# Reordering of the tensor engine's and scalar engine's work within a step of the second attention pass, with the matching semaphore waits moved

A Trainium2 kernel in raw Bass, reviewed for correctness before it was run.

## The reference

~~~python
import numpy as np
import jax
import jax.numpy as jnp
def _softmax(x, axis=-1):
    return jax.nn.softmax(x, axis=axis)
def _gelu(x):
    return jax.nn.gelu(x, approximate=True)
def _silu(x):
    return jax.nn.silu(x)
def _sigmoid(x):
    return jax.nn.sigmoid(x)
def _layernorm(x, axis=-1, eps=1e-05):
    m = jnp.mean(x, axis=axis, keepdims=True)
    v = jnp.var(x, axis=axis, keepdims=True)
    return (x - m) / jnp.sqrt(v + eps)
def _scatter_add(tgt, idx, src, axis=0):
    return tgt.at[idx].add(src)
def _segment_sum(src, seg, n):
    return jax.ops.segment_sum(src, seg, n)
kernel_name = 'mk_flamingo_gated_d2_seqx_r4_d2bd43'
def setup_inputs(seed: int=0):
    np.random.seed(seed)
    _w = jnp.asarray
    def _rec_inputs():
        import jax
        import jax.numpy as jnp
        _rk = jax.random.key(seed)
        x = -0.0002928 + 1 * jax.random.normal(jax.random.fold_in(_rk, 1), (128, 128, 256), jnp.float32)
        _lenS = 128 - jax.random.randint(jax.random.fold_in(_rk, 7), (128,), 0, max(1, 128 // 4) + 1, jnp.int32)
        _lenS2 = 128 - jax.random.randint(jax.random.fold_in(_rk, 8), (128,), 0, max(1, 128 // 4) + 1, jnp.int32)
        _ctx_1024P = jax.random.normal(jax.random.fold_in(_rk, 11), (128, 16, 256), jnp.float32)
        _ctx_1024c = jax.random.dirichlet(jax.random.fold_in(_rk, 511), 0.3 * jnp.ones((16,), jnp.float32), (128, 128))
        _ctx_1024t = jnp.einsum('bsk,bkd->bsd', _ctx_1024c, _ctx_1024P)
        _ctx_1024t = _ctx_1024t * jax.lax.rsqrt(jnp.mean(jnp.square(_ctx_1024t)) + 1e-12) * 0.953939
        ctx_1024 = -1.39393e-06 + 0.999914 * (_ctx_1024t + 0.3 * jax.random.normal(jax.random.fold_in(_rk, 611), (128, 128, 256), jnp.float32))
        _validS = jnp.arange(128)[None, :] < _lenS[:, None]
        _validS2 = jnp.arange(128)[None, :] < _lenS2[:, None]
        _causal = jnp.tril(jnp.ones((128, 128), dtype=bool))
        mask_BxSxS2_ik1 = jnp.where(jnp.broadcast_to(_validS2[:, None, :], (128, 128, 128)), 1, 0).astype(jnp.int32)
        _g = jax.random.normal(jax.random.fold_in(_rk, 9001), (2, 2), jnp.float32)
        _g = jnp.sign(_g) * jnp.maximum(jnp.abs(_g), 1.0) + (_g == 0) * 1.0
        g_xattn = _g[0]
        g_ffn = _g[1]
        return (x, ctx_1024, mask_BxSxS2_ik1, g_xattn, g_ffn)
    x, ctx_1024, mask_BxSxS2_ik1, g_xattn, g_ffn = _rec_inputs()
    def _L0_xattn_setup():
        import jax, jax.numpy as jnp
        import numpy as np
        HEADS = 16
        key = jax.random.key(seed)
        k1, k2, k3 = jax.random.split(key, 3)
        B, S, D = (2, 512, 256)
        return {'query': jax.random.normal(k1, (B, S, D), dtype=jnp.float32), 'key': jax.random.normal(k2, (B, S, D), dtype=jnp.float32), 'value': jax.random.normal(k3, (B, S, D), dtype=jnp.float32)}
    _L0_xattn_all = _L0_xattn_setup()
    _L0_xattn_in = {k: v for k, v in _L0_xattn_all.items() if k in ()}
    del _L0_xattn_all
    def _L0_ffn_setup():
        import jax, jax.numpy as jnp
        import numpy as np
        FEATURES = 256
        D_IN = 256
        def fp8_gemm_optimized(x, input_scale, kernel, kernel_scale):
            s_in = input_scale[0]
            s_k = kernel_scale[0]
            x_q = (x.astype(jnp.float32) / s_in).astype(jnp.float8_e4m3fn)
            k_q = (kernel.astype(jnp.float32) / s_k).astype(jnp.float8_e4m3fn)
            y = jnp.dot(x_q.astype(jnp.float32), k_q.astype(jnp.float32), preferred_element_type=jnp.float32)
            return y * (s_in * s_k)
        key = jax.random.key(seed)
        kx, kk, kb = jax.random.split(key, 3)
        x = jax.random.normal(kx, (4, 2048, D_IN), dtype=jnp.float32)
        limit = np.sqrt(6.0 / (D_IN + FEATURES)).astype(np.float32)
        kernel = jax.random.uniform(kk, (D_IN, FEATURES), dtype=jnp.float32, minval=-limit, maxval=limit).astype(jnp.bfloat16)
        input_scale = jnp.ones((1,), dtype=jnp.float32)
        kernel_scale = jnp.ones((1,), dtype=jnp.float32)
        bias = jnp.zeros((FEATURES,), dtype=jnp.bfloat16)
        return {'x': x, 'kernel': kernel, 'input_scale': input_scale, 'kernel_scale': kernel_scale, 'bias': bias}
    _L0_ffn_all = _L0_ffn_setup()
    _L0_ffn_in = {k: v for k, v in _L0_ffn_all.items() if k in ('kernel', 'input_scale', 'kernel_scale', 'bias')}
    del _L0_ffn_all
    def _L1_xattn_setup():
        import jax, jax.numpy as jnp
        import numpy as np
        INPUT_DIM = 256
        HEADS = 16
        D_K = INPUT_DIM // HEADS
        B, S = (4, 512)
        key = jax.random.key(seed)
        ks = jax.random.split(key, 12)
        scale = 1.0 / np.sqrt(INPUT_DIM)
        inp = {'q': jax.random.normal(ks[0], (B, S, INPUT_DIM), jnp.float32), 'k': jax.random.normal(ks[1], (B, S, INPUT_DIM), jnp.float32), 'v': jax.random.normal(ks[2], (B, S, INPUT_DIM), jnp.float32), 'mask': jax.random.randint(ks[3], (B, S, S), 0, 2, jnp.int32), 'Wq': jax.random.normal(ks[4], (INPUT_DIM, INPUT_DIM), jnp.float32) * scale, 'bq': jnp.zeros((INPUT_DIM,), jnp.float32), 'Wk': jax.random.normal(ks[5], (INPUT_DIM, INPUT_DIM), jnp.float32) * scale, 'bk': jnp.zeros((INPUT_DIM,), jnp.float32), 'Wv': jax.random.normal(ks[6], (INPUT_DIM, INPUT_DIM), jnp.float32) * scale, 'bv': jnp.zeros((INPUT_DIM,), jnp.float32), 'Wo': jax.random.normal(ks[7], (INPUT_DIM, INPUT_DIM), jnp.float32) * scale, 'bo': jnp.zeros((INPUT_DIM,), jnp.float32)}
        return inp
    _L1_xattn_all = _L1_xattn_setup()
    _L1_xattn_in = {k: v for k, v in _L1_xattn_all.items() if k in ('Wq', 'bq', 'Wk', 'bk', 'Wv', 'bv', 'Wo', 'bo')}
    del _L1_xattn_all
    def _L1_ffn_setup():
        import jax, jax.numpy as jnp
        import numpy as np
        EPS = 1e-05
        THRESHOLD = 0.7
        QMAX = 127.0
        def _fake_quant_act(x):
            scale = jnp.maximum(jnp.max(jnp.abs(x)), 1e-08) / QMAX
            q = jnp.round(jnp.clip(x / scale, -QMAX, QMAX)) * scale
            return x + jax.lax.stop_gradient(q - x)
        def _ternary_quant_weight(w):
            absw = jnp.abs(w)
            delta = THRESHOLD * jnp.mean(absw)
            mask = (absw > delta).astype(w.dtype)
            alpha = jnp.sum(absw * mask) / jnp.maximum(jnp.sum(mask), 1.0)
            wq = alpha * jnp.sign(w) * mask
            return w + jax.lax.stop_gradient(wq - w)
        key = jax.random.key(seed)
        k1, k2 = jax.random.split(key)
        B, S, D_IN, D_OUT = (4, 2048, 256, 256)
        x = jax.random.normal(k1, (B, S, D_IN), dtype=jnp.float32)
        weight = jax.random.normal(k2, (D_OUT, D_IN), dtype=jnp.float32) * np.sqrt(2.0 / D_IN)
        gamma = jnp.ones((D_IN,), dtype=jnp.float32)
        beta = jnp.zeros((D_IN,), dtype=jnp.float32)
        return {'x': x, 'weight': weight, 'gamma': gamma, 'beta': beta}
    _L1_ffn_all = _L1_ffn_setup()
    _L1_ffn_in = {k: v for k, v in _L1_ffn_all.items() if k in ('weight', 'gamma', 'beta')}
    del _L1_ffn_all
    return {'x': x, 'ctx_1024': ctx_1024, 'mask_BxSxS2_ik1': mask_BxSxS2_ik1, 'g_xattn': g_xattn, 'g_ffn': g_ffn, 'L0_ffn_kernel': _L0_ffn_in['kernel'], 'L0_ffn_input_scale': _L0_ffn_in['input_scale'], 'L0_ffn_kernel_scale': _L0_ffn_in['kernel_scale'], 'L0_ffn_bias': _L0_ffn_in['bias'], 'L1_xattn_Wq': _L1_xattn_in['Wq'], 'L1_xattn_bq': _L1_xattn_in['bq'], 'L1_xattn_Wk': _L1_xattn_in['Wk'], 'L1_xattn_bk': _L1_xattn_in['bk'], 'L1_xattn_Wv': _L1_xattn_in['Wv'], 'L1_xattn_bv': _L1_xattn_in['bv'], 'L1_xattn_Wo': _L1_xattn_in['Wo'], 'L1_xattn_bo': _L1_xattn_in['bo'], 'L1_ffn_weight': _L1_ffn_in['weight'], 'L1_ffn_gamma': _L1_ffn_in['gamma'], 'L1_ffn_beta': _L1_ffn_in['beta']}
def reference(x, ctx_1024, mask_BxSxS2_ik1, g_xattn, g_ffn, L0_ffn_kernel, L0_ffn_input_scale, L0_ffn_kernel_scale, L0_ffn_bias, L1_xattn_Wq, L1_xattn_bq, L1_xattn_Wk, L1_xattn_bk, L1_xattn_Wv, L1_xattn_bv, L1_xattn_Wo, L1_xattn_bo, L1_ffn_weight, L1_ffn_gamma, L1_ffn_beta):
    import jax
    import jax.numpy as jnp
    def _L0_xattn_ref(query, key, value):
        import jax, jax.numpy as jnp
        import numpy as np
        HEADS = 16
        B, S, D = query.shape
        H = HEADS
        dh = D // H
        q = query.reshape(B, S, H, dh)
        k = key.reshape(B, S, H, dh)
        v = value.reshape(B, S, H, dh)
        scale = 1.0 / jnp.sqrt(jnp.asarray(dh, dtype=query.dtype))
        scores = jnp.einsum('bqhd,bkhd->bhqk', q, k) * scale
        probs = jax.nn.softmax(scores, axis=-1)
        out = jnp.einsum('bhqk,bkhd->bqhd', probs, v)
        return out.reshape(B, S, D)
    def _L0_ffn_ref(x, kernel, input_scale, kernel_scale, bias):
        import jax, jax.numpy as jnp
        import numpy as np
        FEATURES = 256
        D_IN = 256
        def fp8_gemm_optimized(x, input_scale, kernel, kernel_scale):
            s_in = input_scale[0]
            s_k = kernel_scale[0]
            x_q = (x.astype(jnp.float32) / s_in).astype(jnp.float8_e4m3fn)
            k_q = (kernel.astype(jnp.float32) / s_k).astype(jnp.float8_e4m3fn)
            y = jnp.dot(x_q.astype(jnp.float32), k_q.astype(jnp.float32), preferred_element_type=jnp.float32)
            return y * (s_in * s_k)
        dtype = jnp.bfloat16
        x = x.astype(dtype)
        orig_shape = x.shape
        x2 = x.reshape(-1, x.shape[-1])
        y = fp8_gemm_optimized(x2, input_scale, kernel, kernel_scale)
        y = y.astype(dtype) + bias
        return y.reshape(orig_shape[:-1] + (FEATURES,))
    def _L1_xattn_ref(q, k, v, mask, Wq, bq, Wk, bk, Wv, bv, Wo, bo):
        import jax, jax.numpy as jnp
        import numpy as np
        INPUT_DIM = 256
        HEADS = 16
        D_K = INPUT_DIM // HEADS
        B, S = (4, 512)
        bs = q.shape[0]
        def proj(x, W, b):
            return (x @ W.T + b).reshape(bs, -1, HEADS, D_K).transpose(0, 2, 1, 3)
        qh, kh, vh = (proj(q, Wq, bq), proj(k, Wk, bk), proj(v, Wv, bv))
        scores = jnp.einsum('bhqd,bhkd->bhqk', qh, kh) / jnp.sqrt(jnp.float32(D_K))
        scores = jnp.where(mask[:, None] == 0, jnp.float32(-1000000000.0), scores)
        attn = jax.nn.softmax(scores, axis=-1)
        ctx = jnp.einsum('bhqk,bhkd->bhqd', attn, vh)
        concat = ctx.transpose(0, 2, 1, 3).reshape(bs, -1, INPUT_DIM)
        return concat @ Wo.T + bo
    def _L1_ffn_ref(x, weight, gamma, beta):
        import jax, jax.numpy as jnp
        import numpy as np
        EPS = 1e-05
        THRESHOLD = 0.7
        QMAX = 127.0
        def _fake_quant_act(x):
            scale = jnp.maximum(jnp.max(jnp.abs(x)), 1e-08) / QMAX
            q = jnp.round(jnp.clip(x / scale, -QMAX, QMAX)) * scale
            return x + jax.lax.stop_gradient(q - x)
        def _ternary_quant_weight(w):
            absw = jnp.abs(w)
            delta = THRESHOLD * jnp.mean(absw)
            mask = (absw > delta).astype(w.dtype)
            alpha = jnp.sum(absw * mask) / jnp.maximum(jnp.sum(mask), 1.0)
            wq = alpha * jnp.sign(w) * mask
            return w + jax.lax.stop_gradient(wq - w)
        mu = jnp.mean(x, axis=-1, keepdims=True)
        var = jnp.mean(jnp.square(x - mu), axis=-1, keepdims=True)
        xn = (x - mu) * jax.lax.rsqrt(var + EPS) * gamma + beta
        xq = _fake_quant_act(xn)
        wq = _ternary_quant_weight(weight)
        return jnp.einsum('bsi,oi->bso', xq, wq)
    x = x + jnp.tanh(g_xattn[0]) * _L0_xattn_ref(_layernorm(x, axis=-1), ctx_1024, ctx_1024)
    x = x + jnp.tanh(g_ffn[0]) * _L0_ffn_ref(_layernorm(x, axis=-1), L0_ffn_kernel, L0_ffn_input_scale, L0_ffn_kernel_scale, L0_ffn_bias)
    x = x + jnp.tanh(g_xattn[1]) * _L1_xattn_ref(_layernorm(x, axis=-1), ctx_1024, ctx_1024, mask_BxSxS2_ik1, L1_xattn_Wq, L1_xattn_bq, L1_xattn_Wk, L1_xattn_bk, L1_xattn_Wv, L1_xattn_bv, L1_xattn_Wo, L1_xattn_bo)
    x = x + jnp.tanh(g_ffn[1]) * _L1_ffn_ref(_layernorm(x, axis=-1), L1_ffn_weight, L1_ffn_gamma, L1_ffn_beta)
    return x
_drawn_inputs = setup_inputs
def setup_inputs(seed=0):
    import zlib
    import numpy as np
    out = dict(_drawn_inputs(seed))
    spreads = {'g_ffn': (-1.0, 0.2),
     'L0_ffn_bias': (0.0, 0.1),
     'L1_xattn_bq': (0.0, 0.515),
     'L1_xattn_bk': (0.0, 0.8),
     'L1_xattn_bv': (0.0, 0.1),
     'L1_xattn_bo': (0.0, 0.1),
     'L1_ffn_gamma': (1.0, 0.2),
     'L1_ffn_beta': (0.0, 0.1)}
    factors = {}
    for name, (base, spread) in spreads.items():
        noise = np.random.default_rng([zlib.crc32(name.encode()), seed]).standard_normal(out[name].shape)
        drawn = base * np.exp(spread * noise) if base else spread * noise
        out[name] = jnp.asarray(drawn.astype(out[name].dtype))
    for name, factor in factors.items():
        out[name] = (out[name] * factor).astype(out[name].dtype)
    return out
~~~

## The kernel before

This version passed the check below.

Parts that the change does not touch are left out, as marked.

~~~python
from contextlib import ExitStack
import concourse.bass as bass
from concourse import mybir
FP32 = mybir.dt.float32
BF16 = mybir.dt.bfloat16
I32 = mybir.dt.int32
U32 = mybir.dt.uint32
ALU = mybir.AluOpType
ACT = mybir.ActivationFunctionType
AX = mybir.AxisListType
P = 128
D = 256
H = 16
DH = D // H
G = 4
HG = H // G
DC = D // P
VW = DH + 1
RING = 4
UNROLL = 2 * RING
EPS = 1e-5
SCALE = float(DH) ** -0.5
MASKED = -float(2 ** 100)
ROUND = 1.5 * 2.0 ** 23
# ... lines 25 to 29 left out
EXPONENT = 0x7F800000
QMAX = 127.0
THRESHOLD = 0.7
def build(nc, x, ctx, mask, g_xattn, g_ffn, f8_kernel, in_scale, kernel_scale, f8_bias,
          wq, bq, wk, bk, wv, bv, wo, bo, w_tern, gamma, beta, out):
    NB = x.shape[0]
# ... lines 36 to 42 left out
    with stack:
        def sb(name, shape, dt):
            return stack.enter_context(nc.sbuf_tensor(name, shape, dt))
        def ps(name, shape, dt):
            return stack.enter_context(nc.psum_tensor(name, shape, dt))
        def sem(name):
            return stack.enter_context(nc.semaphore(name))
        X = sb("X", [P, NB * D], FP32)
        identf = sb("identf", [P, P], FP32)
        ident = sb("ident", [P, P], BF16)
        gate = sb("gate", [P, 4], FP32)
# ... lines 54 to 70 left out
        U = [sb(f"U{n}", [P, 4, P], FP32)[:, :, :] for n in range(RING)]
        UM = [sb(f"UM{n}", [P, 4, 2, P], FP32)[:, :, :, :] for n in range(RING)]
# ... lines 73 to 78 left out
        a_ctx = [t.rearrange("p c t -> p (c t)") for t in ctx_T]
        a_xn = [sb(f"xn{n}", [P, D], FP32)[:, :] for n in range(2)]
        V = [sb(f"V{n}", [P, H, VW], FP32) for n in range(RING)]
        sh = sb("sh", [P, 4 * P], BF16)[:, :]
# ... lines 83 to 91 left out
        rden = sb("rden", [P, H], FP32)
        attn = sb("attn", [P, D], FP32)
        ff_xy = sb("ff_xy", [P, 2, D], BF16)
        a_y = [sb(f"ff_y{n}", [P, 2, D], BF16)[:, :, :] for n in range(2)]
# ... lines 96 to 123 left out
        bank_exp = [exp_pair[:, n, :, :] for n in range(2)]
        bank_t = [ps(f"bank_t{n}", [P, 512], FP32) for n in range(2)]
        bank_o = ps("bank_o", [P, 512], FP32)
        bank_m = ps("bank_m", [P, 512], FP32)
        bank_tb = [b[:, :].bitcast(BF16) for b in bank_t]
        bank_y = [b.rearrange("p h t -> p (h t)") for b in bank_max + bank_exp]
        bank_x = [b[:, :] for b in (*bank_t, bank_o, bank_m)]
        scratch = UM[0][:, :, :, :].rearrange("p c e t -> p (c e t)")
        scratch2 = UM[1][:, :, :, :].rearrange("p c e t -> p (c e t)")
# ... lines 133 to 135 left out
        CONSTS = 19
# ... lines 137 to 192 left out
        b_n2_used = sem("b_n2_used")
        b_xn_made = sem("b_xn_made")
        b_in_Td = sem("b_in_Td")
        b_in_out = sem("b_in_out")
        b_qk_proj = sem("b_qk_proj")
        b_qk_made = sem("b_qk_made")
        b_masked = sem("b_masked")
        b_mask_made = sem("b_mask_made")
        b_v_proj = sem("b_v_proj")
        b_v_out = sem("b_v_out")
        b_max_seeded = sem("b_max_seeded")
        b_max_scores = sem("b_max_scores")
# ... lines 205 to 211 left out
        b_attn_back = sem("b_attn_back")
        b_attn_normed = sem("b_attn_normed")
        b_cn_Td = sem("b_cn_Td")
        b_cn_out = sem("b_cn_out")
        b_y_made = sem("b_y_made")
# ... lines 217 to 227 left out
        A_LO, A_HI = -7, NB + 9
        A_ALONE = NB - 1
        AB = A_ALONE + 7
        B_ALONE = A_HI - AB
        B_LO, B_HI = -7, NB + 8
        def step_of(run, i):
            run(i, i % UNROLL, lambda off: 0 <= i + off < NB)
        def both_passes(run_a, run_b, settle=lambda: None):
# ... lines 236 to 244 left out
            for i in range(B_ALONE, B_HI):
                step_of(run_b, i)
                if i < 9 or i >= NB - 8:
                    settle()
        def steps_c(run, lo, hi):
# ... lines 250 to 277 left out
        def _(sp):
# ... lines 279 to 309 left out
            def step_b(i, k, live):
                if live(4):
# ... lines 312 to 314 left out
                    else:
                        sp.wait_ge(b_v_proj, i + 1)
                    sp.dma_start(a_ctx[k % RING], out_d[:, i + 4, :]).then_inc(ctx_in[k % RING], 16)
                if live(3):
# ... lines 319 to 343 left out
        def _(pool):
# ... lines 345 to 350 left out
            mine(nc.gpsimd.memset(ident[:, :], 0.0))
            mine(nc.gpsimd.memset(identf[:, :], 0.0))
            settle()
            for m in (ident, identf):
                nc.gpsimd.affine_select(out=m[:, :], in_=m[:, :], compare_op=ALU.not_equal, fill=1.0, base=0,
                                        pattern=[[-1, P]], channel_multiplier=1).then_inc(ident_made, 1)
# ... lines 357 to 370 left out
            def step_a(i, k, live):
                odd = k % 2 == 1
                if odd and (live(3) or live(-5)):
                    s = k // 2 % 2
                    lo, hi = 0 if live(-5) else 2, 4 if live(3) else 2
# ... lines 376 to 393 left out
                if live(-3):
                    pool.wait_ge(a_attn_normed, i - 2)
                    nc.gpsimd.tensor_tensor(xs(i - 3), xs(i - 3), attn[:, :], ALU.add).then_inc(a_x_added, 1)
                if live(1):
                    nc.gpsimd.tensor_scalar(V[s][:, :, 0:DH], a_ctx[s].rearrange("p (h d) -> p h d", d=DH),
                                            gate[:, 0:1], 0.0, ALU.mult, ALU.add).then_inc(a_v_made, 1)
                if live(0):
# ... lines 401 to 407 left out
            def step_b(i, k, live):
                odd = k % 2 == 1
                s = k // 2 % 2
                if odd and (live(5) or live(-7)):
                    lo, hi = 0 if live(-7) else 2, 4 if live(5) else 2
                    pool.wait_ge(b_stats, b_stats_by(i - 1))
# ... lines 414 to 429 left out
                if live(1):
                    if odd:
                        pool.wait_ge(b_qk_made, i + 3)
                    mine(nc.gpsimd.tensor_scalar(k_eo[(k + 1) % 2][:, :, 0, :], kT[(k + 1) % UNROLL], heads_eo[:, 0:1],
                                                 0.0, ALU.mult, ALU.add))
# ... lines 435 to 460 left out
        def _(act):
            act.wait_ge(consts_in, 16 * CONSTS)
            nc.scalar.activation(gate[:, :], gate[:, :], ACT.Tanh).then_inc(gates_made, 1)
            for n in range(4):
                act.wait_ge(set_w_T, n + 1)
                nc.scalar.activation(wT[n][:, :, :].rearrange("p c n -> p (c n)"), bank_t[n % 2][:, :], ACT.Copy)\
                  .then_inc(set_w_out, 1)
            act.wait_ge(set_w_T, 5)
            nc.scalar.activation(tern[:, :, :].rearrange("p c n -> p (c n)"), bank_t[0][:, :], ACT.Copy)\
              .then_inc(tern_made, 1)
            def attn_copy():
                return nc.scalar.activation(attn_T[:, :, :].rearrange("p g t -> p (g t)"), bank_o[:, :], ACT.Copy)
            def exp_of(n):
                return nc.scalar.activation(a_probs[n], exp_pair[:, :, :, :].rearrange("p i h t -> p (i h) t"), ACT.Exp,
# ... lines 475 to 478 left out
            def step_a(i, k, live):
                odd = k % 2 == 1
                if odd and live(2):
                    normed(a_xn[1], i + 2, (k // 2 + 1) % 2, 3).then_inc(a_xn_made, 1)
                if not odd and live(-5):
                    normed(ff_xy[:, 1, :], i - 5, (k + 7) // 2 % 2, 1).then_inc(a_fx_made, 1)
                if live(-2):
                    act.wait_ge(a_scores, 2 * (i - 2) + 1)
                    exp_of(1).then_inc(a_probs_made, 1)
                if live(1):
                    if live(-3):
                        act.wait_ge(*ctx_T_landed(i - 3))
                    act.wait_ge(a_in_Td, i + 2)
                    nc.scalar.activation(U[(k + 1) % RING][:, :, :].rearrange("p c t -> p (c t)"), bank_t[0][:, :],
                                         ACT.Copy).then_inc(a_in_out, 1)
                if odd and live(-9):
                    if live(-13):
                        act.wait_ge(a_y_used, (i - 13) // 2 + 1)
                    act.wait_ge(a_fy_made, (i - 9) // 2 + 1)
                    nc.scalar.activation(a_y[(k + 7) // 2 % 2].rearrange("p b n -> p (b n)"), bank_m[:, :],
                                         ACT.Copy, scale=scales[:, 3:4]).then_inc(a_y_out, 1)
                if live(-2):
                    act.wait_ge(a_scores, 2 * (i - 2) + 2)
                    exp_of(0).then_inc(a_probs_made, 1)
                if odd and (live(3) or live(-5)):
                    act.wait_ge(a_norm, (i + 3) // 2 + 1)
                if odd and live(-5):
                    if live(-7):
                        act.wait_ge(a_ff_scaled, (i - 7) // 2 + 1)
                    normed(ff_xy[:, 0, :], i - 5, k // 2 % 2, 0)
                if not odd and live(2):
                    normed(a_xn[0], i + 2, (k // 2 + 1) % 2, 2).then_inc(a_xn_made, 1)
                if not odd and live(-8):
                    act.wait_ge(a_fq_Td, (i - 8) // 2 + 1)
                    nc.scalar.activation(ff_qT2[:, :, :].rearrange("p c t -> p (c t)"), bank_tb[1][:, 4 * P:8 * P],
                                         ACT.Copy, scale=F8_UP).then_inc(a_fq_out, 1)
                if live(-2):
                    act.wait_ge(a_attn_made, i - 1)
                    attn_copy().then_inc(a_attn_out, 1)
            def exp_seed(ring):
                return nc.scalar.activation(exp_pair[:, :, :, :].rearrange("p i h t -> p (i h) t"),
                                            mask_T[ring].rearrange("p (o t) -> p o t", o=1).broadcast_to([P, H // 2, P]),
                                            ACT.Copy)
            def step_b(i, k, live):
                odd = k % 2 == 1
                if live(5) and not live(4):
                    act.wait_ge(b_primed, 1)
                if live(-2):
                    act.wait_ge(b_scores, 2 * (i - 2) + 1)
                    exp_of(1).then_inc(b_probs_made, 1)
                if live(-2):
                    act.wait_ge(b_probs_made, 2 * (i - 2) + 1)
                    exp_seed(k % 2).then_inc(b_exp_seeded, 1)
                if not odd and live(4):
                    act.wait_ge(b_n1_made, (i + 4) // 2 + 1)
                    for n in range(2):
                        normed(a_xn[n], i + 4 + n, (k // 2 + 1) % 2, 2 + n).then_inc(b_xn_made, 1)
                if live(-7):
                    if odd:
                        act.wait_ge(b_n2_ready, (i - 7) // 2 + 1)
                    if live(-9):
                        act.wait_ge(b_n2_used, i - 8)
                    nc.scalar.activation(n2[k % 2], xs(i - 7), ACT.Identity, bias=col(shift4, i - 7),
                                         scale=col(rstd4, i - 7)).then_inc(b_n2_made, 1)
                if live(1):
                    act.wait_ge(b_v_proj, i + 2)
                    nc.scalar.activation(V[(k + 1) % RING][:, :, 0:DH],
                                         bank_m[:, 0:D].rearrange("p (h d) -> p h d", d=DH), ACT.Copy)\
                      .then_inc(b_v_out, 1)
                if live(-2):
                    act.wait_ge(b_scores, 2 * (i - 2) + 2)
                    exp_of(0).then_inc(b_probs_made, 1)
                if live(-3):
                    act.wait_ge(b_cn_Td, i - 2)
                    nc.scalar.activation(cn_nT.rearrange("p c t -> p (c t)"), bank_t[1][:, D:2 * D], ACT.Copy)\
                      .then_inc(b_cn_out, 1)
                if live(-1):
                    act.wait_ge(*mask_T_landed(i - 1))
                    if live(-2):
                        act.wait_ge(b_probs_made, 2 * (i - 2) + 2)
                    exp_seed((k + 1) % 2).then_inc(b_exp_seeded, 1)
                if live(4):
                    act.wait_ge(b_in_Td, i + 5)
                    nc.scalar.activation(xn_T[:, :, k % 2, :], bank_t[0][:, 0:D].rearrange("p (c t) -> p c t", c=DC),
                                         ACT.Copy).then_inc(b_in_out, 1)
                if live(-2):
                    act.wait_ge(b_attn_made, i - 1)
                    attn_copy().then_inc(b_attn_out, 1)
            both_passes(step_a, step_b)
            act.drain().then_inc(pass_end, 1)
            act.wait_ge(pass_end, 5)
            def step_c(i, k, live):
                if live(0):
                    act.wait_ge(c_Td, i + 1)
                    for c in range(DC):
                        last = nc.scalar.activation(c_f[k][:, c, :, :],
                                                    bank_x[k].rearrange("p (b c t) -> p c b t", b=2, c=DC)[:, c],
                                                    ACT.Identity, bias=gb_T[:, 1, c:c + 1], scale=gb_T[:, 0, c:c + 1])
                    last.then_inc(c_out, 1)
                if live(3):
                    nc.scalar.activation(c_x[(k + 3) % RING][:, 0:D], xs(2 * i + 6), ACT.Identity,
                                         bias=col(shift4, 2 * i + 6), scale=col(rstd4, 2 * i + 6))\
                      .then_inc(c_normed, 1)
            steps_c(step_c, -3, NB // 2)
        @block.vector
        def _(vec):
            own = [0]
            def mine(ins):
                own[0] += 1
                ins.then_inc(vec_own, 1)
                return own[0]
            def settle(n=None):
                vec.wait_ge(vec_own, own[0] if n is None else n)
            v = nc.vector
            a_stats_done, b_stats_done = [0], [0]
            def a_stat_of(ins):
                a_stats_done[0] += 1
                ins.then_inc(a_stats, 1)
                return a_stats_done[0]
            def edge():
                settle()
                vec.wait_ge(a_stats, a_stats_done[0])
                if b_stats_done[0]:
                    vec.wait_ge(b_stats, b_stats_done[0])
            def b_stat_of(ins):
                b_stats_done[0] += 1
                ins.then_inc(b_stats, 1)
# ... lines 606 to 617 left out
            vec.wait_ge(ident_made, 2)
            eo = identf[:, :].rearrange("p (a e d) -> p a e d", e=2, d=DH)
            for e in range(2):
                mine(v.tensor_reduce(heads_eo[:, e:e + 1], eo[:, :, e, :], axis=AX.XY, op=ALU.max))
# ... lines 622 to 629 left out
            for c in range(DC):
                mine(v.tensor_scalar(ff_t[:, :], f8_w[:, c, :], inv_sk[:, :], None, ALU.mult))
                settle()
                mine(round_f8(attn[:, :], ff_t[:, :], ff_e[:, :]))
                settle()
                mine(v.scalar_tensor_tensor(ff_e[:, :], attn[:, :], -1.0, attn[:, :], ALU.mult, ALU.max))
                settle()
                mine(v.tensor_scalar(ff_e[:, :], ff_e[:, :], F8_MOST, None, ALU.is_le))
                settle()
                mine(v.reciprocal(ff_t[:, :], ff_e[:, :]))
                mine(v.tensor_scalar(attn[:, :], attn[:, :], F8_DOWN, None, ALU.mult))
                settle()
                mine(v.scalar_tensor_tensor(f8_w[:, c, :], ff_t[:, :], 0.0, attn[:, :], ALU.mult, ALU.add))
                settle()
            vec.wait_ge(weights_in, 16 * 5)
# ... lines 645 to 649 left out
            vec.wait_ge(tern_tot, 1)
            mine(v.tensor_scalar(nmax[:, 1:2], bank_m[:, 0:1], 1.0 / (D * D), THRESHOLD, ALU.mult, ALU.mult))
            settle()
            mine(v.tensor_scalar(nmax[:, 2:3], nmax[:, 1:2], -1.0, None, ALU.mult))
# ... lines 654 to 664 left out
            vec.wait_ge(tern_tot, 2)
            mine(v.tensor_scalar(nmax[:, 5:6], bank_m[:, 1:2], 1.0, None, ALU.max))
            settle()
            mine(v.reciprocal(nmax[:, 6:7], nmax[:, 5:6]))
            settle()
            mine(v.tensor_tensor(alpha[:, :], bank_m[:, 2:3], nmax[:, 6:7], ALU.mult))
            vec.wait_ge(gates_made, 1)
            vec.wait_ge(bv_out, 1)
# ... lines 673 to 678 left out
            def attn_scaled():
                return v.tensor_tensor(attn[:, :].rearrange("p (h d) -> p h d", d=DH), bank_oh[:, :, 0:DH],
                                       rden[:, :].rearrange("p (h o) -> p h o", o=1).broadcast_to([P, H, DH]),
                                       ALU.mult)
            def max_of(n, k2):
# ... lines 684 to 686 left out
            def step_a(i, k, live):
# ... lines 688 to 693 left out
                if live(-3):
                    vec.wait_ge(a_attn_back, i - 2)
                    n_rden = mine(v.reciprocal(rden[:, :], bank_oh[:, :, DH]))
                if live(5):
                    vec.wait_ge(*x_landed(i + 5))
                    n_bn = a_stat_of(v.bn_stats(st6[:, :], xs(i + 5)))
                if live(-3):
                    settle(n_rden)
                    attn_scaled().then_inc(a_attn_normed, 1)
                if odd and (live(5) or live(-3)) and (live(1) or live(-7)) and not live(0):
                    vec.wait_ge(a_stats_got, (i + 1) // 2 + 1)
                if live(5):
                    vec.wait_ge(a_stats, n_bn)
                    a_stat_of(v.bn_aggr(a_stat[:, s, 2 + n, :], st6[:, :]))
                if odd and live(-7):
                    vec.wait_ge(a_fx_made, (i - 7) // 2 + 1)
                    v.tensor_scalar(a_t, ff_xy[:, :, :].rearrange("p b n -> p (b n)"), scales[:, 2:3],
                                    None, ALU.mult).then_inc(a_ff_scaled, 1)
                if not odd and live(-8):
                    if live(-10) and not live(0):
                        vec.wait_ge(a_fq_Td, (i - 10) // 2 + 1)
                    vec.wait_ge(a_grid_added, (i - 8) // 2 + 1)
# ... lines 716 to 720 left out
                if odd and live(-7):
                    vec.wait_ge(a_ff_scaled, (i - 7) // 2 + 1)
                    n_e = mine(v.tensor_scalar(a_e.bitcast(U32), a_t.bitcast(U32), EXPONENT, None, ALU.bitwise_and))
                if not odd and live(-10):
                    vec.wait_ge(a_y_out, (i - 10) // 2 + 1)
                    n_y = mine(v.tensor_tensor(y, y, f8_bias_bc[:, :].rearrange("p (b n) -> p b n", b=1)
# ... lines 727 to 730 left out
                if odd and live(-7):
                    settle(n_e)
                    v.tensor_scalar(a_e, a_e, F8_LEAST, F8_ROUND, ALU.max, ALU.mult).then_inc(a_grid_made, 1)
                if not odd and live(-10):
                    settle(n_y)
                    v.scalar_tensor_tensor(xs2(i - 10), y.rearrange("p b n -> p (b n)"), gate[:, 2:3],
# ... lines 737 to 743 left out
            def step_b(i, k, live):
                odd = k % 2 == 1
                s, n = (k + 1) // 2 % 2, (k + 1) % 2
                if live(5) and not live(4):
                    vec.wait_ge(b_primed, 1)
                if live(-4):
                    vec.wait_ge(b_y_made, i - 3)
                    v.scalar_tensor_tensor(xs(i - 4), bank_m[:, D:2 * D], gate[:, 1:2], xs(i - 4),
                                           ALU.mult, ALU.add).then_inc(b_y_added, 1)
                if live(-5):
# ... lines 754 to 762 left out
                if live(-3):
                    vec.wait_ge(b_attn_back, i - 2)
                    mine(v.reciprocal(rden[:, :], bank_oh[:, :, DH]))
                    settle()
                    attn_scaled().then_inc(b_attn_normed, 1)
                if live(1):
                    vec.wait_ge(*mask_landed(i + 1))
                    v.tensor_scalar(mask_b[(k + 1) % RING], mask_i[(k + 1) % 2], 0.0, MASKED,
                                    ALU.is_equal, ALU.mult).then_inc(b_mask_made, 1)
                def biased(pair, part):
                    return v.tensor_tensor(pair.rearrange("p c b t -> p c (b t)"),
                                           bank_t[0][:, :].rearrange("p (c n) -> p c n", c=DC),
                                           bqk_T[:, part * DC:(part + 1) * DC].rearrange("p (c o) -> p c o", o=1)
                                           .broadcast_to([P, DC, 2 * P]), ALU.add)
                if odd and live(1) or not odd and live(2):
                    vec.wait_ge(b_qk_proj, i + 3)
                    (biased(k_pair[(k + 1) // 2 % RING], 1) if odd else biased(q_pair[(k + 2) // 2 % 2], 0))\
                        .then_inc(b_qk_made, 1)
                if odd and (live(7) or live(-5)) and (live(3) or live(-9)) and not live(0):
                    vec.wait_ge(b_stats_got, (i + 3) // 2 + 1)
                if live(-5):
# ... lines 784 to 827 left out
            steps_c(step_c, -3, NB // 2 + 1)
        @block.tensor
        def _(pe):
            pe.wait_ge(ident_made, 2)
            pe.wait_ge(weights_in, 16 * 5)
            mm = nc.tensor.matmul
            def weight_T(n):
                w = X[:, (NB - 10 + 2 * n) * D:(NB - 8 + 2 * n) * D]
                for ic in range(DC):
                    for oc in range(DC):
                        last = nc.tensor.transpose(
                            bank_t[n % 2][:, (ic * DC + oc) * P:(ic * DC + oc + 1) * P],
                            w[:, oc * D + ic * P:oc * D + (ic + 1) * P], identf[:, :])
                last.then_inc(set_w_T, 1)
            for n in range(4):
# ... lines 843 to 845 left out
            pe.wait_ge(tern_sum, 1)
            mm(bank_m[:, 0:1], ones, nmax[:, 0:1], start=True, stop=True).then_inc(tern_tot, 1)
            pe.wait_ge(tern_sum, 2)
            mm(bank_m[:, 1:3], ones, nmax[:, 3:5], start=True, stop=True).then_inc(tern_tot, 1)
            pe.wait_ge(set_w_out, 4)
            weight_T(4)
# ... lines 852 to 857 left out
            def attn_transposes(ctx_of=None):
                for g in range(G):
                    if ctx_of is not None and g >= 2:
                        pe.wait_ge(*ctx_landed(ctx_of + g - 2, 1))
                    last = nc.tensor.transpose(bank_o[:, g * P:(g + 1) * P], attn_T[:, g, :], identf[:, :])
                return last
            def add_shift(n, ring, start, masked=0):
# ... lines 865 to 881 left out
            def fill_a(i, n, k, live):
# ... lines 883 to 885 left out
                if live(-2):
# ... lines 887 to 890 left out
                    add_shift(n, k % 2, True, i + 1 if live(0) and n == 0 else 0)
                elif live(0):
                    pe.wait_ge(a_masked, i + 1)
                for c in range(DC):
# ... lines 895 to 906 left out
            def step_a(i, k, live):
# ... lines 908 to 912 left out
                if live(1):
                    s = (k + 1) % RING
                    pe.wait_ge(a_xn_made, i + 2)
                    for n in range(DC):
                        nc.tensor.transpose(bank_t[0][:, n * P:(n + 1) * P], a_xn[(k + 1) % 2][:, n * P:(n + 1) * P],
                                            identf[:, :])
                    pe.wait_ge(*ctx_landed(i + 1, 0))
                    for n in range(DC):
                        last = nc.tensor.transpose(bank_t[0][:, (DC + n) * P:(DC + n + 1) * P],
                                                   a_ctx[s][:, n * P:(n + 1) * P], identf[:, :])
                    last.then_inc(a_in_Td, 1)
                if odd and live(-9):
                    pe.wait_ge(a_fq_out, (i - 9) // 2 + 1)
                    for b in range(2):
                        for c in range(DC):
                            last = mm(bank_m[:, b * D:(b + 1) * D], ff_qT2[:, DC * b + c, :], f8_w[:, c, :],
                                      start=c == 0, stop=c == DC - 1)
                    last.then_inc(a_fy_made, 1)
                fill_a(i, 1, k, live)
                if live(-2):
                    if live(-3):
                        pe.wait_ge(a_attn_normed, i - 2)
                    if not live(0):
                        pe.wait_ge(a_v_made, i - 1)
                if live(-2):
                    for c in range(DC):
                        for j in range(HG):
                            weigh((k + 2) % RING, 1, c, j)
                if not odd and live(-8):
                    pe.wait_ge(a_fq_made, (i - 8) // 2 + 1)
                    for n in range(2 * DC):
                        last = nc.tensor.transpose(bank_tb[1][:, (4 + n) * P:(5 + n) * P],
                                                   ff_qq[:, n // DC, n % DC * P:(n % DC + 1) * P], ident[:, :])
                    last.then_inc(a_fq_Td, 1)
                if live(-2):
# ... lines 948 to 951 left out
                    last.then_inc(a_attn_made, 1)
            def fill_b(i, n, k, live):
                now = (qT[k % RING], k_eo[k % 2])
                before = (kT[(k + 6) % UNROLL], q_eo[(k + 2) % RING])
                lo, hi = 2 * n, 2 * (1 - n)
                for c in range(DC):
                    if live(0):
                        if c == 0:
                            pe.wait_ge(b_max_seeded, 2 * i + n + 1)
                        max_mm(lo, c, now, False)
                        last = max_mm(lo + 1, c, now, False)
                        if c == DC - 1:
                            last.then_inc(b_max_scores, 1)
                    if live(-2):
                        if c == 0:
                            pe.wait_ge(b_exp_seeded, 2 * (i - 2) + n + 1)
                        exp_mm(hi, c, before)
                        exp_mm(hi + 1, c, before)
                if live(-2):
                    if n == 0:
                        pe.wait_ge(*sh_T_landed(i - 2, 1))
                    add_shift(n, k % 2, False).then_inc(b_scores, 1)
            def step_b(i, k, live):
                odd = k % 2 == 1
                if live(5) and not live(4):
                    for b in bank_max + bank_exp:
                        last = mm(b, ident[:, :], ident[:, :].rearrange("p (o t) -> p o t", o=1)
                                  .broadcast_to([P, HG, P]), start=True, stop=True, skip_group_check=True)
                    last.then_inc(b_primed, 1)
                if live(0) and not live(-3):
                    pe.wait_ge(b_masked, i + 1)
                if live(-2) and not live(2):
                    pe.wait_ge(b_shift_made, i - 1)
                fill_b(i, 0, k, live)
                if live(-3):
                    pe.wait_ge(b_attn_out, i - 2)
                    attn_transposes(i + 1 if odd and live(1) else None).then_inc(b_attn_back, 1)
                elif odd and live(1):
                    for b in range(1, 3):
                        pe.wait_ge(*ctx_landed(i + b, 1))
                if live(3):
                    pe.wait_ge(b_in_out, i + 4)
                def project_pair(w, src):
                    for n in range(DC):
                        for c in range(DC):
                            if n == 1 and c == 0 and live(-1):
                                pe.wait_ge(b_shift_made, i)
                            last = mm(bank_t[0][:, n * D:(n + 1) * D].rearrange("p (b t) -> p b t", b=2),
                                      w[:, c, n * P:(n + 1) * P], src(c), start=c == 0, stop=c == DC - 1)
                    last.then_inc(b_qk_proj, 1)
                if odd and live(1):
                    project_pair(wkT, lambda c: ctx_pair[(k + 1) // 2 % 2][:, :, c, :])
                elif not odd and live(2):
                    project_pair(wqT, lambda c: xn_T[:, c, :, :])
                if live(-4):
                    pe.wait_ge(b_y_added, i - 3)
                if live(1) and not live(-2) and (k + AB) % 2 == 1:
                    pe.wait_ge(a_y_out, (i + AB - 9) // 2 + 1)
                if live(1):
                    for c in range(DC):
                        last = mm(bank_m[:, 0:D], ctx_T[(k + 1) % RING][:, c, :], wvT[:, c, :],
                                  start=c == 0, stop=c == DC - 1)
                    last.then_inc(b_v_proj, 1)
                fill_b(i, 1, k, live)
                if live(-2):
                    if live(-3):
                        pe.wait_ge(b_attn_normed, i - 2)
                    for c in range(DC):
                        for j in range(HG):
                            if live(4) and c == 0 and j == 2:
                                pe.wait_ge(b_xn_made, i + 5)
                            weigh((k + 2) % RING, 1, c, j)
                if live(-3):
                    if not live(-2):
                        pe.wait_ge(b_attn_normed, i - 2)
                    for c in range(DC):
                        last = nc.tensor.transpose(bank_t[1][:, D + c * P:D + (c + 1) * P], attn[:, c * P:(c + 1) * P],
                                                   identf[:, :])
                    last.then_inc(b_cn_Td, 1)
                if odd and live(1) or not odd and live(2):
                    pe.wait_ge(b_qk_made, i + 3)
                if live(4):
                    if not live(-2):
                        pe.wait_ge(b_xn_made, i + 5)
                    for c in range(DC):
                        last = nc.tensor.transpose(bank_t[0][:, c * P:(c + 1) * P], a_xn[k % 2][:, c * P:(c + 1) * P],
                                                   identf[:, :])
                    last.then_inc(b_in_Td, 1)
                if live(-2):
                    for c in range(DC):
                        for j in range(HG):
                            if c == 0 and j == 0:
                                pe.wait_ge(b_probs_made, 2 * (i - 2) + 2)
                            if live(1) and c == 0 and j == 1:
                                pe.wait_ge(b_v_out, i + 2)
                            if live(1) and c == 0 and j == 2:
                                pe.wait_ge(b_masked, i + 2)
                            last = weigh((k + 2) % RING, 0, c, j)
                    last.then_inc(b_attn_made, 1)
                elif live(1):
                    pe.wait_ge(b_v_out, i + 2)
                if live(-3):
                    pe.wait_ge(b_cn_out, i - 2)
                    for c in range(DC):
                        last = mm(bank_m[:, D:2 * D], cn_nT[:, c, :], woT[:, c, :], start=c == 0, stop=c == DC - 1)
                    last.then_inc(b_y_made, 1)
            both_passes(step_a, step_b)
            pe.drain().then_inc(pass_end, 1)
            pe.wait_ge(pass_end, 5)
            def step_c(i, k, live):
                if live(2):
                    s = (k + 2) % RING
                    pe.wait_ge(c_normed, i + 3)
                    for n in range(2 * DC):
                        if n == DC:
                            pe.wait_ge(c_normed_v, i + 3)
                        last = nc.tensor.transpose(bank_x[s][:, n * P:(n + 1) * P], c_x[s][:, n * P:(n + 1) * P],
                                                   identf[:, :])
                    last.then_inc(c_Td, 1)
                if live(0):
                    pe.wait_ge(c_q_made, i + 1)
                    y = bank_y[k % RING]
                    for n in range(2 * DC):
                        last = mm(y[:, n // DC * D:(n // DC + 1) * D], c_qT[k][:, n % DC, n // DC, :],
                                  tern[:, n % DC, :], start=n % DC == 0, stop=n % DC == DC - 1)
                    last.then_inc(c_y_made, 1)
            steps_c(step_c, -2, NB // 2)
INPUTS = ['x', 'ctx_1024', 'mask_BxSxS2_ik1', 'g_xattn', 'g_ffn', 'L0_ffn_kernel', 'L0_ffn_input_scale',
          'L0_ffn_kernel_scale', 'L0_ffn_bias', 'L1_xattn_Wq', 'L1_xattn_bq', 'L1_xattn_Wk', 'L1_xattn_bk',
          'L1_xattn_Wv', 'L1_xattn_bv', 'L1_xattn_Wo', 'L1_xattn_bo', 'L1_ffn_weight', 'L1_ffn_gamma',
          'L1_ffn_beta']
def kernel(**inputs):
    import numpy as np
    import concourse.bacc as bacc
    from concourse.bass_utils import run_bass_kernel_spmd
    nc = bacc.Bacc("TRN2", target_bir_lowering=False, num_devices=1)
    arrays, args = {}, []
    for name in INPUTS:
        a = np.ascontiguousarray(inputs[name])
        arrays[f"in_{name}"] = a
        args.append(nc.dram_tensor(f"in_{name}", a.shape, mybir.dt.from_np(a.dtype), kind="ExternalInput").ap())
    shape = arrays["in_x"].shape
    args.append(nc.dram_tensor("out_y", shape, FP32, kind="ExternalOutput").ap())
    build(nc, *args)
    r = run_bass_kernel_spmd(nc, [arrays], core_ids=[0])
    return r.results[0]["out_y"]
~~~

## The change

The change reshapes one trip of pass B. The second score fill, the transposes of the normalised attention and the transposes of the next normalised input now run before the value projection. The two halves of the probability-times-V matmuls then run back to back. The scalar engine copies `cn_nT` before it copies V out of `bank_m`, and the tensor engine waits for `b_v_out` only where the output projection writes `bank_m` again, so it stalls less on the scalar engine.

~~~diff
--- before.py
+++ after.py
@@ -539,20 +539,20 @@
                     if live(-9):
                         act.wait_ge(b_n2_used, i - 8)
                     nc.scalar.activation(n2[k % 2], xs(i - 7), ACT.Identity, bias=col(shift4, i - 7),
                                          scale=col(rstd4, i - 7)).then_inc(b_n2_made, 1)
-                if live(1):
-                    act.wait_ge(b_v_proj, i + 2)
-                    nc.scalar.activation(V[(k + 1) % RING][:, :, 0:DH],
-                                         bank_m[:, 0:D].rearrange("p (h d) -> p h d", d=DH), ACT.Copy)\
-                      .then_inc(b_v_out, 1)
                 if live(-2):
                     act.wait_ge(b_scores, 2 * (i - 2) + 2)
                     exp_of(0).then_inc(b_probs_made, 1)
                 if live(-3):
                     act.wait_ge(b_cn_Td, i - 2)
                     nc.scalar.activation(cn_nT.rearrange("p c t -> p (c t)"), bank_t[1][:, D:2 * D], ACT.Copy)\
                       .then_inc(b_cn_out, 1)
+                if live(1):
+                    act.wait_ge(b_v_proj, i + 2)
+                    nc.scalar.activation(V[(k + 1) % RING][:, :, 0:DH],
+                                         bank_m[:, 0:D].rearrange("p (h d) -> p h d", d=DH), ACT.Copy)\
+                      .then_inc(b_v_out, 1)
                 if live(-1):
                     act.wait_ge(*mask_T_landed(i - 1))
                     if live(-2):
                         act.wait_ge(b_probs_made, 2 * (i - 2) + 2)
@@ -1002,8 +1002,26 @@
                 if odd and live(1):
                     project_pair(wkT, lambda c: ctx_pair[(k + 1) // 2 % 2][:, :, c, :])
                 elif not odd and live(2):
                     project_pair(wqT, lambda c: xn_T[:, c, :, :])
+                fill_b(i, 1, k, live)
+                if live(-3):
+                    pe.wait_ge(b_attn_normed, i - 2)
+                    for c in range(DC):
+                        if c == 1 and live(4):
+                            pe.wait_ge(b_xn_made, i + 5)
+                        last = nc.tensor.transpose(bank_t[1][:, D + c * P:D + (c + 1) * P], attn[:, c * P:(c + 1) * P],
+                                                   identf[:, :])
+                    last.then_inc(b_cn_Td, 1)
+                if odd and live(1) or not odd and live(2):
+                    pe.wait_ge(b_qk_made, i + 3)
+                if live(4):
+                    if not live(-3):
+                        pe.wait_ge(b_xn_made, i + 5)
+                    for c in range(DC):
+                        last = nc.tensor.transpose(bank_t[0][:, c * P:(c + 1) * P], a_xn[k % 2][:, c * P:(c + 1) * P],
+                                                   identf[:, :])
+                    last.then_inc(b_in_Td, 1)
                 if live(-4):
                     pe.wait_ge(b_y_added, i - 3)
                 if live(1) and not live(-2) and (k + AB) % 2 == 1:
                     pe.wait_ge(a_y_out, (i + AB - 9) // 2 + 1)
@@ -1011,48 +1029,24 @@
                     for c in range(DC):
                         last = mm(bank_m[:, 0:D], ctx_T[(k + 1) % RING][:, c, :], wvT[:, c, :],
                                   start=c == 0, stop=c == DC - 1)
                     last.then_inc(b_v_proj, 1)
-                fill_b(i, 1, k, live)
-                if live(-2):
-                    if live(-3):
-                        pe.wait_ge(b_attn_normed, i - 2)
+                if live(-2):
                     for c in range(DC):
                         for j in range(HG):
-                            if live(4) and c == 0 and j == 2:
-                                pe.wait_ge(b_xn_made, i + 5)
                             weigh((k + 2) % RING, 1, c, j)
-                if live(-3):
-                    if not live(-2):
-                        pe.wait_ge(b_attn_normed, i - 2)
-                    for c in range(DC):
-                        last = nc.tensor.transpose(bank_t[1][:, D + c * P:D + (c + 1) * P], attn[:, c * P:(c + 1) * P],
-                                                   identf[:, :])
-                    last.then_inc(b_cn_Td, 1)
-                if odd and live(1) or not odd and live(2):
-                    pe.wait_ge(b_qk_made, i + 3)
-                if live(4):
-                    if not live(-2):
-                        pe.wait_ge(b_xn_made, i + 5)
-                    for c in range(DC):
-                        last = nc.tensor.transpose(bank_t[0][:, c * P:(c + 1) * P], a_xn[k % 2][:, c * P:(c + 1) * P],
-                                                   identf[:, :])
-                    last.then_inc(b_in_Td, 1)
-                if live(-2):
                     for c in range(DC):
                         for j in range(HG):
                             if c == 0 and j == 0:
                                 pe.wait_ge(b_probs_made, 2 * (i - 2) + 2)
-                            if live(1) and c == 0 and j == 1:
-                                pe.wait_ge(b_v_out, i + 2)
                             if live(1) and c == 0 and j == 2:
                                 pe.wait_ge(b_masked, i + 2)
                             last = weigh((k + 2) % RING, 0, c, j)
                     last.then_inc(b_attn_made, 1)
-                elif live(1):
-                    pe.wait_ge(b_v_out, i + 2)
                 if live(-3):
                     pe.wait_ge(b_cn_out, i - 2)
+                    if live(1):
+                        pe.wait_ge(b_v_out, i + 2)
                     for c in range(DC):
                         last = mm(bank_m[:, D:2 * D], cn_nT[:, c, :], woT[:, c, :], start=c == 0, stop=c == DC - 1)
                     last.then_inc(b_y_made, 1)
             both_passes(step_a, step_b)
~~~

## The check

The check is the build for the chip, then a run in the instruction-level simulator with its race detector on. The run must end, and the outputs must be finite and agree with the reference within bounds. The ways it can end:

A. it passes
B. a data race: two accesses to the same memory (SBUF, PSUM or DRAM) that nothing orders, a PSUM bank conflict among them
C. a semaphore race: a wait that different increments can meet, or an increment or clear that is not ordered with a wait and can change what the wait sees
D. deadlock or hang: instructions wait on each other for ever, whether the build finds the cycle, the simulator stops, or the run times out
E. NaN or inf turns up in an output or on the way
F. wrong values: finite, but they differ from the reference by more than the check allows
G. a read of memory that was never written or still holds another tile's data, or an access out of bounds
H. the build refuses the kernel: no space, an operand or instruction that the hardware rules do not allow, or a check of the builder such as low-precision accumulation
I. the chip stops the program with an error

## The review, before the run

Riskiest is `bank_m`. In pass B the V projection fills columns 0:D and the output projection fills D:2D. In pass A's tail the FFN matmul fills both halves.

**`bank_m` inside pass B.**
- V projection of step i against the V copy of step i-1: the direct wait is gone for early steps. `pe.wait_ge(b_in_out, i + 4)` under `live(3)` comes from a later ACT instruction of step i-1, so it covers that copy. For the last steps `b_attn_out` does. The old code already let a later instruction's increment cover earlier ones on the same engine, as `c_out` does.
- V projection against the DVE read of the D:2D half: `pe.wait_ge(b_y_added, i - 3)` still precedes it. Safe.
- Output projection against the V copy: `if live(1): pe.wait_ge(b_v_out, i + 2)` precedes it. Safe.

**`bank_m` between the passes.** `AB = NB + 6 = 134`, so B steps -7..2 share trips with A steps 127..136. The B wait `a_y_out >= (i + AB - 9) // 2 + 1` names the same trip's A result, so A must come before B on PE.
- A's odd steps 133 and 135 satisfy `live(-9)` and write all of `bank_m`. They share trips with B steps -1 and 1.
- B(0) projects V of block 1 into `bank_m[:, 0:D]`. At i = 0 neither `live(-2)` nor `live(-3)` holds, so this projection is now PE's last work in the trip.
- The old code then took `elif live(1): pe.wait_ge(b_v_out, i + 2)`, that is `b_v_out >= 2`. The change deletes it, and the replacement sits under `live(-3)`, which first holds at i = 3.
- Next on PE is A(135). Its shown attention guards are dead, and its FFN matmul waits only for `a_fq_out >= (135 - 9) // 2 + 1 = 64`.
- ACT makes increment 64 in A(134), before B(0)'s V copy in its queue. It says nothing about that copy.
- So `mm(bank_m[:, b * D:(b + 1) * D], ff_qT2...)` can start right after the V projection, while ACT reads `bank_m[:, 0:D]` into `V[1]`. Nothing orders the write after the read. The Trainium skill's PSUM page calls PE and ACT on one bank and quadrant at once a collision, so the overlap is unsafe whichever columns are touched.
- The `a_y_out` wait in B(1) protects only the opposite direction. B(-1) is followed by even A(134) and B(1) by even A(136), neither of which writes `bank_m`. Exactly one trip is exposed.

**V ring.** Weigh at step i reads V of block i-2, copied in ACT step i-3. PE's `b_in_out` or `b_attn_out` waits cover it. The overwrite of a slot follows `b_v_proj`, which follows the last weigh of that slot. Safe apart from block 1's possibly damaged data.

**`bank_o` and probabilities.** Weigh 1 still follows `b_attn_normed >= i - 2`, now taken at the attention transposes under `live(-3)`. Its probabilities are covered by the `b_exp_seeded` wait in `fill_b(i, 1)`, since ACT seeds after waiting for `b_probs_made`. Weigh 0 keeps its own wait.

**`bank_t[1]`, `cn_nT`.** PE's output projection of step i-1 waited for `b_cn_out` before the next transposes. ACT rewrites `cn_nT` only after the next `b_cn_Td`. Safe.

**`bank_t[0]`, `a_xn`, `xn_T`.** The input transposes still wait for `b_qk_made`. `b_xn_made >= i + 5` is taken at c == 1 when `live(-3)`, otherwise before the transposes, so i = 2 is covered. Safe.

**Deadlock.** PE now produces second scores, `b_cn_Td`, `b_v_proj`, `b_attn_made`. ACT consumes them in that order. `b_qk_made` and `b_y_added` need only earlier PE work. No cycle found.

**Counts, shapes, numerics.** Each semaphore keeps one increment per live step, and operands and dtypes are unchanged.

Least trusted: the trip from B(0) to A(135), where the deleted `b_v_out` wait was the only order.

A 5%, B 87%, C 1%, D 2%, E 0.5%, F 3%, G 0.5%, H 0.5%, I 0.5%

Forecast: B

## The result

The version failed with a data race.

~~~text
PsumBankConflict: PSUM bank conflict (core 0): Activation READ(bank_m) and the earlier PE WRITE(bank_m) both use PSUM bank 7, partitions 0-31, and nothing orders them: the earlier instruction is PE instruction #6206 and engine Activation is only synchronized with PE instructions through #6202. Two engines may not access one 2048-byte PSUM bank within the same 32-partition quadrant at the same time, reads included and whether or not their bytes overlap (here partitions 0-127 on PE and 0-127 on Activation): the bank is one single-ported RAM per partition and the hardware does not arbitrate. On trn2 the NEFF runs to completion and NRT reports TRAINIUM_NC_ERROR_TYPE_PSUM_COLLISION (NRT_EXEC_COMPLETED_WITH_ERR, code 1004), a colliding read can return corrupted data and a colliding Activation or DVE write is mostly dropped; measured for every pairing of a PE write, an Activation read or write and a DVE read or write in one block, clean across quadrants and across banks. Order the two with a semaphore wait, or put them on different banks. (neuron-cc's scheduler fences such pairs, in a pass concourse does not run; Tile serializes the accesses to each PSUM bank.)
Prior Instruction I-26395 :  PE Matmult out=[dt.float32@bank_m_set+256:[[512, 128], [1, 256]]] in=[dt.bfloat16@f8_w_set+256:[[512, 128], [1, 256]], dt.bfloat16@ff_qT2_set+384:[[512, 128], [1, 128]]] start_tensor_calc=False stop_tensor_calc=True tile_size=(128, 128) tile_position=(0, 0)  update:S[a_fy_made]++1
Current Instruction I-8832 : ACT Activation wait:S[b_v_proj]>=2 out=[dt.float32@V1_set:[[272, 128], [17, 16], [1, 16]]] in=[dt.float32@bank_m_set:[[512, 128], [1, 256]], 0, 1, 0] func=ActivationFunctionType.Copy  update:S[b_v_out]++1
~~~

## The repair

A later version passed the same check. Against the failing version:

~~~diff
--- before.py
+++ after.py
@@ -1043,18 +1043,20 @@
                             last = weigh((k + 2) % RING, 0, c, j)
                     last.then_inc(b_attn_made, 1)
                 if live(-3):
                     pe.wait_ge(b_cn_out, i - 2)
                     if live(1):
                         pe.wait_ge(b_v_out, i + 2)
                     for c in range(DC):
                         last = mm(bank_m[:, D:2 * D], cn_nT[:, c, :], woT[:, c, :], start=c == 0, stop=c == DC - 1)
                     last.then_inc(b_y_made, 1)
+                elif live(1):
+                    pe.wait_ge(b_v_out, i + 2)
             both_passes(step_a, step_b)
             pe.drain().then_inc(pass_end, 1)
             pe.wait_ge(pass_end, 5)
             def step_c(i, k, live):
                 if live(2):
                     s = (k + 2) % RING
                     pe.wait_ge(c_normed, i + 3)
                     for n in range(2 * DC):
                         if n == DC:
~~~

## Why

**The fault.** The change removes the wait on `b_v_out` from pass B steps in which `live(-3)` is false. Before, two lines covered them: `elif live(1):` followed by `pe.wait_ge(b_v_out, i + 2)`, and the wait inside the second weigh loop. The only new wait stands inside `if live(-3):`, which first holds at i = 3. Steps -1 to 2 project V into `bank_m[:, 0:D]` and then let the tensor engine go on without a `b_v_out` wait.

**Which trips.** With NB = 128, `A_ALONE` is 127 and `AB` is 134. B steps -7 to 2 alternate with A steps 127 to 136. The calls inside `both_passes` are in lines left out. The order A before B within a pair follows from B(1), which waits on the tensor engine for an `a_y_out` count that the scalar engine reaches only after the FFN matmuls of A(135) on that same tensor engine. So the tensor engine runs A(134), B(0), A(135), B(1).

**The order of events.**
1. In B(0), `live(-2)` and `live(-3)` are both false, so the V projection of block 1 is the engine's last work. It raises `b_v_proj` to 2.
2. The scalar engine may now copy `bank_m[:, 0:D]` into `V[1]`.
3. The tensor engine enters A(135), an odd step with `live(-9)` true. Its FFN matmuls wait for `a_fq_out` to reach (135 - 9) // 2 + 1 = 64.
4. Increment 64 comes from the scalar engine in A(134), ahead of the copy in its queue. It does not show that the copy is done.
5. The four FFN matmuls write both halves of `bank_m` while the copy may still be reading.

**The message.** The scalar instruction waits for `S[b_v_proj]>=2` and writes `V1_set`: this is B(0). The tensor instruction reads `f8_w_set+256` and `ff_qT2_set+384`, so c = 1 and b = 1, the last of the four FFN matmuls. The copy is synchronised through #6202 and the write is #6206. That fits the last V projection matmul at #6202 and the four FFN matmuls at #6203 to #6206, though the listing does not number them.

The pair named touches different columns: the write starts at element 256 and the read covers elements 0 to 255. The conflict named is therefore one of bank and quadrant. The b = 0 matmuls write the very columns being read, and nothing orders them with the copy either.

**The repair.** `elif live(1):` with `pe.wait_ge(b_v_out, i + 2)` is attached to `if live(-3):` at the end of the step. In B(0) it requires `b_v_out` to reach 2 before the tensor engine enters A(135). This is a true order between the copy and the matmuls, so it cures the race. It brings no cycle: in B(0) the copy needs only the projection already issued and earlier scalar work.

The branch also fires at i = -1, 1 and 2. A(134) and A(136) are even and run no FFN matmul, and no A step follows B(2). The V projections of B(0) to B(3) wait for `b_in_out`, which the scalar engine raises after the copy of the step before. By the code, only i = 0 is needed; a repair limited to that step is not run. The other lines in the repair's diff are unchanged context.

**Not settled.** The output shows one conflict. That the failing version held no other fault, beyond any that the added waits also cure, is shown only by the repaired version passing with nothing else changed.

## On a chip

By the Trainium skill's PSUM page, a tensor engine write and a scalar engine read on one bank and quadrant at the same time raise an error, and the read may return wrong data. By the code, the b = 0 FFN matmuls can also overwrite the V projection of block 1 before it is copied to `V[1]`, which would spoil that block's attention output. The two would have to overlap or swap in time, which the code allows because both can start just after the projection, but no chip run is shown.

## The review in hindsight

The review forecast B and named the exact pair: the V copy of B(0) on the scalar engine against the FFN matmuls of A(135) on the tensor engine. The deciding step was to ask what the tensor engine does after the last instruction of B(0), across the boundary into the other pass, and not only within one step of pass B. It then checked the one wait left in front of those matmuls, `a_fq_out >= (135 - 9) // 2 + 1 = 64`, and found that its increment comes before the copy in the scalar engine's queue.

It also worked out A before B within a pair from the `a_y_out` wait, and by parity found that only one trip was exposed. The tool's operands, `b_v_proj` at 2 and `V1_set`, agree with that trip. One sentence is loose: `b_probs_made` gets two increments per live step, not one, though the change does not alter that count.

## What to carry to other kernels

When a wait moves under a narrower condition, list the trips where the old condition held and the new one does not, and find what orders each of them now. Where two software pipelines alternate on one engine and share a PSUM bank, follow that engine into the other pipeline's next step, because a ramp-up step may end with the bank still being read. A wait on an increment that comes earlier in the reader's own queue proves nothing about the later read. Disjoint columns do not help: by the Trainium skill's PSUM page, ordering is needed per bank and quadrant.
